# A change to a kernel

A Trainium2 kernel in raw Bass. Each change is traced through the code before it is run; then its result is given, and at the end why.

## The inputs

From the reference program:

~~~python
kernel_name = 'mk_decoder_preln_d4_seqx_r8_b63dd3'
~~~

The reference program's inputs, by name, type and shape:

~~~text
x: float32 [8, 128, 128]
ctx_1024: float32 [8, 128, 128]
mask_Bx1xSxS2_ik1: int32 [8, 1, 128, 128]
L0_attn_Wi: float32 [128, 128]
L0_attn_Wf: float32 [128, 128]
L0_attn_Wg: float32 [128, 128]
L0_attn_Wo: float32 [128, 128]
L0_attn_ni: float32 [128]
L0_attn_nf: float32 [128]
L0_attn_ng: float32 [128]
L0_attn_no: float32 [128]
L0_attn_nout: float32 [128]
L0_xattn_Wq: float32 [128, 128]
L0_xattn_Wk: float32 [128, 128]
L0_xattn_Wv: float32 [128, 128]
L0_xattn_Wo: float32 [128, 128]
L0_xattn_q_norm_w: float32 [8]
L0_xattn_k_norm_w: float32 [8]
L0_ffn_Wg: float32 [128, 8]
L0_ffn_bg: float32 [8]
L0_ffn_We: float32 [8, 128, 128]
L0_ffn_be: float32 [8, 128]
L1_attn_WQ: float32 [128, 128]
L1_attn_WK: float32 [128, 128]
L1_attn_WV: float32 [128, 128]
L1_attn_WO: float32 [128, 128]
L1_xattn_Wq: float32 [128, 128]
L1_xattn_bq: float32 [128]
L1_xattn_Wkv: float32 [128, 256]
L1_xattn_bkv: float32 [256]
L1_xattn_Wo: float32 [128, 128]
L1_xattn_bo: float32 [128]
L1_ffn_Wg: float32 [128, 6]
L1_ffn_bg: float32 [6]
L1_ffn_W1: float32 [6, 128, 256]
L1_ffn_b1: float32 [6, 256]
L1_ffn_W2: float32 [6, 256, 128]
L1_ffn_b2: float32 [6, 128]
L2_attn_Wq: float32 [128, 128]
L2_attn_Wk: float32 [128, 128]
L2_attn_Wv: float32 [128, 128]
L2_attn_Wo: float32 [128, 128]
L2_attn_omega: float32 [128, 64]
L2_attn_W1: float32 [128, 512]
L2_attn_b1: float32 [512]
L2_attn_W2: float32 [512, 128]
L2_attn_b2: float32 [128]
L2_attn_gamma: float32 [128]
L2_attn_beta: float32 [128]
L2_xattn_Wq: float32 [128, 128]
L2_xattn_bq: float32 [128]
L2_xattn_Wk: float32 [128, 128]
L2_xattn_bk: float32 [128]
L2_xattn_Wv: float32 [128, 128]
L2_xattn_bv: float32 [128]
L2_xattn_Wo: float32 [128, 128]
L2_xattn_bo: float32 [128]
L2_ffn_gate_w: float32 [16, 128]
L2_ffn_w_gate: float32 [16, 128, 64]
L2_ffn_w_up: float32 [16, 128, 64]
L2_ffn_w_down: float32 [16, 64, 128]
L2_ffn_sw_gate: float32 [128, 64]
L2_ffn_sw_up: float32 [128, 64]
L2_ffn_sw_down: float32 [64, 128]
L3_attn_W_KQV: float32 [384, 128]
L3_attn_W_O: float32 [128, 128]
L3_xattn_Wk: float32 [128, 128]
L3_xattn_Wv: float32 [128, 128]
L3_xattn_bv: float32 [128]
L3_xattn_Wq: float32 [128, 128]
L3_xattn_bq: float32 [128]
L3_xattn_Wo: float32 [128, 128]
L3_xattn_bo: float32 [128]
L3_ffn_routing_token: float32 [128]
L3_ffn_light_gamma: float32 [128]
L3_ffn_light_w1: float32 [128, 64]
L3_ffn_light_b1: float32 [64]
L3_ffn_light_w2: float32 [64, 128]
L3_ffn_light_b2: float32 [128]
L3_ffn_heavy_gamma: float32 [128]
L3_ffn_heavy_w1: float32 [128, 512]
L3_ffn_heavy_b1: float32 [512]
L3_ffn_heavy_w2: float32 [512, 128]
L3_ffn_heavy_b2: float32 [128]
~~~

## The kernel

This version passes the check below. Parts that the changes do not touch are left out, as marked.

~~~python
from contextlib import ExitStack
import numpy as np
import concourse.bass as bass
from concourse import mybir
F32 = mybir.dt.float32
BF16 = mybir.dt.bfloat16
I32 = mybir.dt.int32
ALU = mybir.AluOpType
ACT = mybir.ActivationFunctionType
AX = mybir.AxisListType
P = 128
B = 8
GB = 4
GROUPS = B // GB
W4 = GB * P
H = 16
# ... lines 17 to 22 left out
MH, MD = 2, 64
# ... lines 24 to 52 left out
CONSTS = [("ident", P), ("heads", HG), ("c0", HD), ("s0", HD), ("c3", HD), ("s3", HD), ("keepT", P), ("tri", E0 * E0), ("ident3", E2)]
BCONSTS = [("identb", P), ("causalb", P), ("alibi0", H * P), ("alibi1", H // 2 * P), ("alibi2", H // 2 * P)]
def offsets(plan):
    at, out = 0, {}
# ... lines 57 to 66 left out
def weave(*programs):
    at = [next(p, None) for p in programs]
    while any(a is not None for a in at):
        i = min((a, i) for i, a in enumerate(at) if a is not None)[1]
        at[i] = next(programs[i], None)
def build(nc, x_d, ctx_d, mask_d, w_d, r_d, c_d, k_d, b_d, out_d, marks):
    stack = ExitStack()
    known = dict(marks)
    def sb(name, shape, dt=F32):
        return stack.enter_context(nc.sbuf_tensor(name, shape, dt))
    wt = sb("wt", [P, NW])
    rowt = sb("rowt", [P, NR])
    colt = sb("colt", [P, NC])
    kt = sb("kt", [P, NK])
    bt = sb("bt", [P, NB], BF16)
    ones = sb("ones", [P, P])
# ... lines 83 to 88 stand in the diff
    wtmp = sb("wtmp", [P, 4 * P])
    cw = [sb(f"cw{n}", [P, HD]) for n in range(2)]
    sw = [sb(f"sw{n}", [P, HD]) for n in range(2)]
    gwT = sb("gwT", [P, E2])
    gwn = sb("gwn", [E2, P])
    gsc = sb("gsc", [E2, 2])
    pairs = sb("pairs", [3 * E2, E2 * HE2], BF16)
    rt_s = sb("rt_s", [P, B])
    rt_r = sb("rt_r", [B, P])
    rt_b, rt_e, rt_k = sb("rt_b", [B, P]), sb("rt_e", [B, P]), sb("rt_k", [B, P])
    rt_u = sb("rt_u", [B, 2])
    rt_f = sb("rt_f", [P, B])
    class Tiles:
        def __init__(self, g):
            def own(name, shape, dt=F32):
                return sb(f"{name}{g}", shape, dt)
            self.x = own("x", [P, GB, P])
            self.xn = own("xn", [P, GB, P])
            self.xnT = own("xnT", [P, W4])
# ... lines 108 to 112 left out
            self.pr = big[:, 0:4 * W4].rearrange("p (h k) -> p h k", k=P)
            self.PT = big[:, 4 * W4:8 * W4].rearrange("p (h k) -> p h k", k=P)
            self.hid = big[:, :].rearrange("p (n c) -> p n c", c=W4)
            self.ta, self.tb = self.PT[:, 0:12, :], self.PT[:, 12:16, :]
            self.s12, self.s12b, self.deq = own("s12", [P, 12]), own("s12b", [P, 12]), own("deq", [P, 12])
            self.ndeq = own("ndeq", [P, 4])
            self.s4, self.s4b = own("s4", [P, 8]), own("s4b", [P, 8])
            self.sq = own("sq", [P, 3, GB])
            self.v2, self.y2 = (own(n, [P, 2 * GB * H]) for n in ("v2", "y2"))
            qk = own("qk", [P, 2 * W4])
            self.QT, self.KT = qk[:, 0:W4], qk[:, W4:2 * W4]
            self.qT3 = qk[:, :].bitcast(BF16)[:, 0:3 * W4].rearrange("p (j n) -> p j n", j=3)
# ... lines 125 to 141 left out
    tiles = [Tiles(g) for g in range(GROUPS)]
    ps = stack.enter_context(nc.psum_tensor("ps", [P, 8 * 512], F32))
    def banks_of(g):
        def bank(i, n=1):
            return ps[:, (4 * g + i) * 512:(4 * g + i + n) * 512]
# ... lines 147 to 149 left out
    EARLIER = (all_banks[:, 1:4, :], all_banks[:, 4:7, :])
    VALUES = tuple(all_banks[:, k, :] for k in (0, 7))
# ... lines 152 to 155 left out
    def w(name, rows=P):
        at, n = WOFF[name]
        return wt[0:rows, at:at + n]
    def row(name, rows=P):
        at, n = ROFF[name]
# ... lines 161 to 164 left out
        at, n = KOFF[name]
# ... lines 166 to 168 left out
    ident = const("ident")
    def bconst(name):
        at, n = BOFF[name]
# ... lines 172 to 175 left out
    loaded = {n: stack.enter_context(nc.semaphore(f"loaded_{n}"))
# ... lines 177 to 188 left out
        def step(self, name=None):
            n = self.count[self.sem] = self.count.get(self.sem, 0) + 1
            if name is not None:
                marks[self.group, f"{self.layer}.{name}"] = (self.sem, n)
            return semaphores[self.sem], 1
        def at(self, name, group=None):
            g = None if name.startswith("pre.") else self.group if group is None else group
            sem, n = known.get((g, name), ("pre_vector", 1))
            return semaphores[sem], n
        def last(self, back=0):
            return semaphores[self.sem], self.count[self.sem] - back
# ... lines 200 to 212 left out
    def _(sp):
        def load_weights(l):
            at = WOFF[WPLAN[l][0][0]][0]
            n = sum(c for _, c in WPLAN[l])
            sp.dma_start(wt[:, at:at + n], w_d[:, at:at + n]).then_inc(loaded[l], 16)
        sp.dma_start(tiles[0].x[:, :, :], x_d[0:GB, :, :].rearrange("b p d -> p b d")).then_inc(loaded["x0"], 16)
        sp.dma_start(tiles[1].x[:, :, :], x_d[GB:B, :, :].rearrange("b p d -> p b d")).then_inc(loaded["x1"], 16)
        sp.dma_start(rowt[:, :], r_d.to_broadcast([P, NR])).then_inc(loaded["rows"], 16)
# ... lines 221 to 327 left out
    def _(pe):
        def mm(out, lhsT, rhs, start=True, stop=True, **k):
            return pe.matmul(out, lhsT, rhs, start=start, stop=stop, **k)
        p = Steps("tensor")
        p.begin("pre")
        pe.wait_ge(loaded["consts"], 32)
        def program(g):
            s, t, bank = Steps("tensor", g), tiles[g], banks_of(g)
            x, xn, xnT, ctxT, QT, KT, pr, PT, hid = t.x, t.xn, t.xnT, t.ctxT, t.QT, t.KT, t.pr, t.PT, t.hid
            def seq(bk, b):
                return bank(bk)[:, b * P:(b + 1) * P]
# ... lines 339 to 342 left out
            def project_rows(bk, srcT, weight, name):
                for b in range(GB):
                    ins = mm(seq(bk, b), srcT[:, b * P:(b + 1) * P], weight)
                ins.then_inc(*s.step(name))
            def project_cols(bk, srcT, weight, name):
                mm(bank(bk), weight, srcT[:, :]).then_inc(*s.step(name))
            def attend(n, l):
# ... lines 350 to 359 left out
                def masked(u):
                    if 2 * u + g >= 3:
                        pe.wait_ge(*s.at(f"{l}.exp{(2 * u + g - 3) // 2}", 1 - g))
                    elif u:
                        pe.wait_ge(*s.at(f"{l}.QT", 1))
# ... lines 365 to 374 left out
                def turned(u):
# ... lines 376 to 378 left out
                    ins.then_inc(*s.step(f"T{u}"))
                def weighted(u):
# ... lines 381 to 387 left out
                    ins.then_inc(*s.step(f"O{u}"))
# ... lines 389 to 394 left out
                pe.wait_ge(*s.at(f"{l}.KT"))
                pe.wait_ge(*s.at(f"{l}.vaug"))
                if l == "L1x":
                    pe.wait_ge(loaded["alibi"], 16)
# ... lines 399 to 401 left out
                if l in ("L1x", "L2x"):
                    yield n, 4
                    pe.wait_ge(*s.at(f"{l}.xnT"))
                    project_cols(0, xnT, w(f"{l}_wq"), "q")
                yield n, 20
                pe.wait_ge(*s.at(f"{l}.QT"))
# ... lines 408 to 425 left out
            def out_proj(n, l, weight):
                yield n, 130
                pe.wait_ge(*s.at(f"{l}.co{GB - 1}"))
                turn_rows(3 * g, t.co, "coTp")
                yield n, 131
                pe.wait_ge(*s.at(f"{l}.coT"))
                project_rows(3 - 3 * g, t.coT, weight, "y")
            def gates(bk, weight, n):
                for b in range(GB):
                    ins = mm(bank(bk)[:, b * n:(b + 1) * n], xnT[:, b * P:(b + 1) * P], weight)
# ... lines 436 to 440 left out
            def turn_gates(n, l, k):
                yield n, 12
                pe.wait_ge(*s.at(f"{l}.gw"))
                for b in range(GB):
                    ins = pe.transpose(bank(3)[0:k, b * P:(b + 1) * P], t.gw[:, b, 0:k], ident)
                ins.then_inc(*s.step("gwTp"))
            def gate_bias(n, l, k, bias, phase):
                yield n, phase
                pe.wait_ge(*s.at(f"{l}.gwT"))
                for b in range(GB):
                    ins = mm(seq(3, b), t.gwTT[0:k, b * P:(b + 1) * P], bias)
                ins.then_inc(*s.step("gb"))
            for n, l in enumerate(LAYERS[1:STAGES + 1]):
                s.begin(l)
                if l != "L0a":
                    yield n, 0
                    if g == 0:
                        pe.wait_ge(loaded[l], 16)
                if l in ("L0x", "L1x", "L2x", "L3x"):
                    if l == "L0x":
                        pe.wait_ge(*s.at("L0a.kraw"))
# ... lines 462 to 467 stand in the diff
                    turn_rows(3, xn, "xnTp")
                if l == "L0a":
                    yield n, 2
                    pe.wait_ge(loaded[f"ctx{g}"], 16)
                    turn_rows(3, t.cin, "cTp")
                    yield n, 4
                    pe.wait_ge(*s.at("L0a.q3"))
                    pe.wait_ge(*s.at("L0a.q3a"))
                    for j in range(3):
                        for b in range(GB):
                            ins = pe.transpose(seq(j, b), t.ta[:, j * GB + b, :], ident)
                    ins.then_inc(*s.step("q3Tp"))
                    if g == 0:
# ... lines 481 to 483 left out
                        mm(ps[:, 7 * 512:7 * 512 + 4], ones[:, :], wabs[:, :]).then_inc(*p.step("wsum"))
# ... lines 485 to 487 left out
                    for j in range(3):
                        for b in range(GB):
                            ins = mm(seq(j, b), t.qT3[:, j, b * P:(b + 1) * P], wtern[:, j * P:(j + 1) * P])
                    ins.then_inc(*s.step("ifg"))
                    if g == GROUPS - 1:
                        yield n, 7
                        pe.wait_ge(*p.at("pre.gwn"))
                        pe.transpose(bank(3)[:, 0:E2], gwn[:, :], ident[0:E2, 0:E2]).then_inc(*p.step("gwTp"))
                    yield n, 12.5
                    pe.wait_ge(*s.at("L0a.ctxT"))
                    if g == 0:
                        pe.wait_ge(loaded["L0x"], 16)
                    pe.wait_ge(*s.at("L0a.ms1"))
                    project_rows(2, ctxT, w("L0x_wk"), "k")
# ... lines 502 to 512 left out
                if l in ("L0x", "L3a"):
                    yield n, 4
                    pe.wait_ge(*s.at(f"{l}.xnT"))
# ... lines 516 to 533 left out
                if l == "L1a":
                    yield n, 4
                    pe.wait_ge(*s.at("L1a.xnT"))
# ... lines 537 to 545 left out
                if l == "L0f":
                    yield n, 4
                    pe.wait_ge(*s.at("L0f.xnT"))
                    gates(3, w("L0f_wg"), E0)
                    for e in range(E0):
# ... lines 551 to 553 left out
                        for b in range(GB):
                            ins = mm(seq(e % 3, b), xnT[:, b * P:(b + 1) * P], w("L0f_we")[:, e * P:(e + 1) * P])
# ... lines 556 to 560 left out
                if l == "L1f":
                    yield n, 4
                    pe.wait_ge(*s.at("L1f.xnT"))
                    gates(3, w("L1f_wg"), E1)
                    def hidden(e):
                        for c in range(2):
# ... lines 567 to 569 left out
                            mm(bank(c), w("L1f_w1")[:, k * P:(k + 1) * P], xnT[:, :]).then_inc(*s.step(f"a{k}"))
# ... lines 571 to 574 left out
                    for e in range(E1):
                        yield n, 20 + 4 * e
                        if e + 1 < E1:
                            hidden(e + 1)
                        yield n, 22 + 4 * e
                        pe.wait_ge(*s.at(f"L1f.h{2 * e + 1}"))
                        if e:
                            pe.wait_ge(*s.at(f"L1f.x{e - 1}.{GB - 1}"))
                        for b in range(GB):
                            for c in range(2):
                                ins = mm(seq(2, b), hid[:, 2 * (e % 2) + c, b * P:(b + 1) * P],
# ... lines 586 to 622 stand in the diff
                        ins.then_inc(*s.step(f"O{h}"))
                    yield n, 24
                    pe.wait_ge(*s.at("L2a.co3"))
                    turn_rows(2, t.co, "coTp")
                    yield n, 26
                    pe.wait_ge(*s.at("L2a.coT"))
                    project_rows(3, t.coT, w("L2a_wo"), "y")
                    yield n, 32
                    pe.wait_ge(*s.at("L2a.hn"))
                    turn_rows(2, t.tc, "hTp")
                    yield n, 34
                    pe.wait_ge(*s.at("L2a.hT"))
                    for c in range(4):
                        mm(bank(c), w("L2a_w1")[:, c * P:(c + 1) * P], KT).then_inc(*s.step(f"f{c}"))
                    yield n, 36
                    pe.wait_ge(*s.at("L2a.g3"))
                    for b in range(GB):
                        for c in range(4):
                            ins = mm(seq(0, b), hid[:, c, b * P:(b + 1) * P], w("L2a_w2")[:, c * P:(c + 1) * P], start=c == 0, stop=c == 3)
                    ins.then_inc(*s.step("y2"))
                if l == "L2f":
                    yield n, 4
                    pe.wait_ge(*s.at("L2f.xnT"))
                    gates(3, gwT[:, :], E2)
                    def gate_up(c):
# ... lines 648 to 650 left out
                        mm(bank(0)[0:r, :], w("L2f_wg")[:, c * P:(c + 1) * P] if c < 8 else w("L2f_sg"), xnT[:, :]).then_inc(*s.step(f"g{c}"))
                        mm(bank(1)[0:r, :], w("L2f_wu")[:, c * P:(c + 1) * P] if c < 8 else w("L2f_su"), xnT[:, :]).then_inc(*s.step(f"u{c}"))
# ... lines 653 to 663 left out
                    for c in range(10):
                        yield n, 20 + 4 * c
                        if c < 8:
                            if c:
                                pe.wait_ge(*s.at(f"L2f.act{c - 1}"))
                            mm(bank(2), pairs[:, c * P:(c + 1) * P], t.gwsT[:, :]).then_inc(*s.step(f"spread{c}"))
# ... lines 670 to 680 left out
                if l == "L3x":
                    yield n, 4
                    pe.wait_ge(*s.at("L3x.xnT"))
                    project_cols(0, xnT, w("L3x_wq"), "q")
                    yield n, 6
                    pe.wait_ge(*s.at("L3x.QT"))
                    pe.wait_ge(*s.at("L3x.KT"))
# ... lines 688 to 695 left out
                    pe.wait_ge(*s.at("L3x.PT"))
                    for b in range(GB):
                        ins = mm(seq(1, b), t.tc[:, b, :], PT[:, b, :])
                    ins.then_inc(*s.step("O"))
# ... lines 700 to 702 left out
                if l == "L3f":
                    if g == GROUPS - 1:
# ... lines 705 to 707 left out
                        pe.transpose(bank(2)[0:B, 0:P], rt_s[:, :], ident).then_inc(*s.step("sT"))
# ... lines 709 to 714 left out
                    mm(bank(0)[0:HE2, :], w("L3f_lw1"), QT).then_inc(*s.step("a0"))
                    if g == GROUPS - 1:
                        pe.wait_ge(*s.at("L3f.smin"))
                    for c in range(4):
# ... lines 719 to 721 left out
                        mm(bank((c + 1) % 4), w("L3f_hw1")[:, c * P:(c + 1) * P], KT).then_inc(*s.step(f"a{c + 1}"))
# ... lines 723 to 730 left out
                    for b in range(GB):
                        if g == GROUPS - 1 and b == 2:
                            pe.wait_ge(*s.at("L3f.f"))
                            pe.transpose(banks_of(0)(3)[:, 0:B], rt_e[:, :], ident[0:B, 0:B]).then_inc(*s.step("fT"))
# ... lines 735 to 740 left out
    def _(act):
        p = Steps("scalar")
        act.wait_ge(loaded["rows"], 32)
        act.wait_ge(loaded["consts"], 32)
        act.wait_ge(*p.at("pre.vv"))
        def program(g):
            s, t, bank = Steps("scalar", g), tiles[g], banks_of(g)
            QT, KT, pr, PT, hid, tc = t.QT, t.KT, t.pr, t.PT, t.hid, t.tc
            def read(out, src, need, name):
                act.wait_ge(*s.at(f"{s.layer}.{need}"))
                act.activation(out, src, ACT.Copy).then_inc(*s.step(name))
            def rounded(k, name):
                act.wait_ge(*s.at(f"L0a.{name}_s"))
                for i in range(k - k // 3, k):
                    act.activation(t.ta[:, i, :], t.ta[:, i, :], ACT.Identity, scale=t.s12b[:, i:i + 1], bias=magic[:, 0:1]).then_inc(*s.step(name + "a"))
            def logarithm(m, need):
                part = slice(m * GB * H, (m + 1) * GB * H)
                act.wait_ge(*s.at(need))
                act.activation(t.y2[:, part], t.v2[:, part], ACT.Ln, bias=tiny[:, 0:1], scale=1.0 / HD).then_inc(*s.step("log"))
            def inverse_root(m, name):
                part = slice(m * GB * H, (m + 1) * GB * H)
                act.wait_ge(*s.last())
                act.activation(t.y2[:, part], t.y2[:, part], ACT.Exp, scale=-0.5).then_inc(*s.step(name))
            def values():
                act.wait_ge(*s.at(f"{s.layer}.v"))
                V = bank(2).rearrange("p (b h d) -> p b h d", b=GB, h=H)
                act.activation(t.vaug[:, :, :, 0:HD], V, ACT.Copy).then_inc(*s.step("vaug"))
            def attend(n, l):
                for u in range(UNITS):
                    yield n, beat(g, u, 4)
                    act.wait_ge(*s.at(f"{l}.T{u}"))
                    if u >= 2:
                        act.wait_ge(*s.at(f"{l}.O{u - 2}"))
                    half = PT[:, (u % 2) * HH:(u % 2 + 1) * HH, :].rearrange("p (i j) k -> p i j k", i=2)
                    act.activation(half, heads_of(pair(g, u)), ACT.Exp, scale=SCALES[l]).then_inc(*s.step(f"exp{u}"))
# ... lines 776 to 782 left out
            def weighted_out(b, l):
                read(t.ot[b], VALUES[g], f"O{2 * b + 1}", f"OT{b}")
            for n, l in enumerate(LAYERS[1:STAGES + 1]):
                s.begin(l)
                if l in ("L1x", "L2x", "L3x"):
                    yield n, 1
                    act.wait_ge(*s.at(f"{l}.k"))
                    if l == "L3x":
                        act.activation(KT, bank(1), ACT.Copy).then_inc(*s.step("KT"))
                    else:
                        act.activation(KT, bank(1), ACT.Identity, bias=col(f"{l}_bk")).then_inc(*s.step("KT"))
                if l == "L0x":
                    yield n, 0.2
                    logarithm(1, "L0a.kv")
                    yield n, 0.4
# ... lines 798 to 803 stand in the diff
                if l == "L0a":
                    read(t.ctxT[:, :], bank(3), "cTp", "ctxT")
                    yield n, 3
                    rounded(12, "q3")
                    yield n, 4.5
                    act.wait_ge(*s.at("L0a.q3Tp"))
                    act.activation(t.qT3, bank(0, 3).rearrange("p (j n) -> p j n", j=3), ACT.Identity, bias=magic[:, 1:2]).then_inc(*s.step("q3i"))
                    yield n, 7
                    act.wait_ge(*s.at("L0a.ndeq"))
                    act.wait_ge(*s.at("L0a.ifg"))
                    for b in range(GB):
                        act.activation(tc[:, b, :], bank(1)[:, b * P:(b + 1) * P], ACT.Exp, scale=t.ndeq[:, b:b + 1]).then_inc(*s.step("ef"))
# ... lines 816 to 824 left out
                    act.activation(tc[:, :, :], tc[:, :, :], ACT.Exp, scale=-float(P)).then_inc(*s.step("f128"))
# ... lines 826 to 852 left out
                if l in ("L1a", "L1x", "L2x"):
                    yield n, 5
                    act.wait_ge(*s.at(f"{l}.q"))
                    if l == "L1a":
                        act.activation(QT, bank(0), ACT.Copy).then_inc(*s.step("QT"))
                    else:
                        act.activation(QT, bank(0), ACT.Identity, bias=col(f"{l}_bq")).then_inc(*s.step("QT"))
                    if l == "L1a":
                        read(KT, bank(1), "k", "KT")
# ... lines 862 to 876 left out
                if l == "L0f":
                    act.wait_ge(*s.at("L0f.gw"))
                    for e in range(0, E0, 2):
# ... lines 880 to 884 left out
                        for b in range(GB):
                            act.activation(hid[:, e // 2, b * P:(b + 1) * P], bank(e % 3)[:, b * P:(b + 1) * P], ACT.Copy,
                                           scale=t.gw[:, b, e:e + 1]).then_inc(*s.step(f"x{e}.{b}"))
                if l == "L1f":
                    for i in range(2, 2 * E1):
                        e, c = divmod(i, 2)
                        yield n, 16 + 4 * e
                        act.wait_ge(*s.at(f"L1f.a{i}"))
                        if e >= 2:
                            act.wait_ge(*s.at(f"L1f.e{e - 2}"))
# ... lines 895 to 913 stand in the diff
                    yield n, 33
                    act.wait_ge(*s.at("L2a.hTp"))
                    act.activation(KT, bank(2), ACT.Identity, bias=col("beta"), scale=col("gamma")).then_inc(*s.step("hT"))
                    yield n, 35
                    for c in range(4):
                        act.wait_ge(*s.at(f"L2a.f{c}"))
                        act.activation(hid[:, c, :], bank(c), ACT.Relu, bias=col("L2a_b1", c)).then_inc(*s.step(f"g{c}"))
                if l == "L2f":
                    yield n, 6
                    act.wait_ge(*s.at("L2f.lgs"))
                    act.activation(t.lgm[:, :, :], t.lgm[:, :, :], ACT.Exp, scale=-1.0).then_inc(*s.step("lge"))
# ... lines 925 to 932 left out
                if l == "L3x":
                    yield n, 5
                    act.wait_ge(*s.at("L3x.q"))
                    act.activation(QT, bank(0), ACT.Identity, bias=col("L3x_bq")).then_inc(*s.step("QT"))
                    yield n, 8
                    act.wait_ge(*s.at("L3x.sub"))
                    act.activation(pr[:, 0:GB, :], pr[:, 0:GB, :], ACT.Exp, scale=float(P) ** -0.5).then_inc(*s.step("exp"))
                    yield n, 11
                    read(PT[:, 0:GB, :], four(bank(0)), "Tp", "PT")
                    yield n, 13
                    read(t.coT[:, :], bank(1), "O", "coT")
                if l == "L3f":
# ... lines 945 to 947 left out
                    for b in range(GB):
                        act.activation(tc[:, b, :], t.xn[:, b, :], ACT.Copy, scale=t.s4b[:, b:b + 1]).then_inc(*s.step("xr"))
# ... lines 950 to 955 left out
                    act.activation(QT, bank(3), ACT.Copy, scale=col("L3f_lg")).then_inc(*s.step("lT"))
                    act.activation(KT, bank(3), ACT.Copy, scale=col("L3f_hg")).then_inc(*s.step("hT"))
# ... lines 958 to 969 left out
    def _(dve):
        def wide(v, n=P):
            return v.unsqueeze(2).to_broadcast([P, v.shape[1], n])
# ... lines 973 to 977 left out
        def ternary():
            dve.wait_ge(loaded["L0a"], 16)
            wv = w("L0a_w").rearrange("p (m n) -> p m n", m=4)
            dve.tensor_reduce(wabs[:, :], wv, AX.X, ALU.add, apply_absolute_value=True).then_inc(*p.step("wabs"))
# ... lines 982 to 985 left out
            dve.reciprocal(wrec[:, :], wmean[:, :]).then_inc(*p.step())
            dve.wait_ge(*p.last())
            wtv = wtmp[:, :].rearrange("p (m n) -> p m n", m=4)
            for m in range(4):
                dve.tensor_scalar(wtv[:, m, :], wv[:, m, :], wrec[:, m:m + 1], MAGIC, ALU.mult, ALU.add).then_inc(*p.step())
# ... lines 991 to 994 left out
        def gate_norm():
# ... lines 996 to 998 left out
            dve.tensor_reduce(gsc[:, 0:1], gwn[:, :], AX.X, ALU.add).then_inc(*p.step())
# ... lines 1000 to 1006 left out
            dve.tensor_copy(pairs[:, :].rearrange("p (e k) -> p e k", e=E2),
                            const("ident3")[0:3 * E2, :].unsqueeze(2).to_broadcast([3 * E2, E2, HE2])).then_inc(*p.step("pairs"))
# ... lines 1009 to 1012 left out
        def program(g):
            s, t, bank = Steps("vector", g), tiles[g], banks_of(g)
            x, xn, tc, td, ta, tb, s4, s4b, s12, s12b, deq = t.x, t.xn, t.tc, t.td, t.ta, t.tb, t.s4, t.s4b, t.s12, t.s12b, t.deq
            pr, PT, hid, lg, lgm, sel, gw, gt, eq, qT3 = t.pr, t.PT, t.hid, t.lg, t.lgm, t.sel, t.gw, t.gt, t.eq, t.qT3
            def variance(src, eps, name):
                for b in range(GB):
                    dve.bn_stats(t.st[:, b, :], src[:, b, :]).then_inc(*s.step())
# ... lines 1020 to 1023 left out
                dve.tensor_scalar(t.ve[:, :], t.mv[:, :, 1], eps, None, ALU.add).then_inc(*s.step(name))
            def square_norm(mul, add, op):
                dve.wait_ge(*s.at(f"{s.layer}.var_r"))
                dve.tensor_tensor(s4[:, 0:GB], t.rs[:, :], t.rs[:, :], ALU.mult).then_inc(*s.step())
                dve.wait_ge(*s.last())
                dve.tensor_tensor(s4[:, 0:GB], s4[:, 0:GB], t.mv[:, :, 1], ALU.mult).then_inc(*s.step())
                dve.wait_ge(*s.last())
                dve.tensor_scalar(s4[:, 0:GB], s4[:, 0:GB], mul, add, ALU.mult, op).then_inc(*s.step("ms"))
            def squares(src):
                for b in range(GB):
                    dve.scalar_tensor_tensor(tb[:, b, :], src[:, b, :], 1.0, src[:, b, :], ALU.mult, ALU.mult,
                                             accum_out=s4[:, b:b + 1]).then_inc(*s.step())
                dve.wait_ge(*s.last())
            def mean_square(src, eps, name):
                squares(src)
                dve.tensor_scalar(s4[:, 0:GB], s4[:, 0:GB], 1.0 / P, eps, ALU.mult, ALU.add).then_inc(*s.step(name))
            def by_rms(dst, src, weight=None):
                for b in range(GB):
                    if weight is None:
                        dve.tensor_scalar(dst[:, b, :], src[:, b, :], s4b[:, b:b + 1], None, ALU.mult).then_inc(*s.step())
                    else:
                        dve.scalar_tensor_tensor(dst[:, b, :], src[:, b, :], s4b[:, b:b + 1], row(weight), ALU.mult, ALU.mult).then_inc(*s.step())
# ... lines 1046 to 1076 left out
            def attend(n, l):
                def normal():
                    dve.wait_ge(*s.at(f"{l}.OR{GB - 2}"))
                    O = EARLIER[g].rearrange("p b (h d) -> p b h d", h=H)
# ... lines 1081 to 1084 left out
                def normal_last():
                    dve.wait_ge(*s.at(f"{l}.OR{GB - 1}"))
                    O = VALUES[g].rearrange("p (h d) -> p h d", h=H)
# ... lines 1088 to 1117 left out
            def add(n, l, bk, need="y", name="x", phase=200):
# ... lines 1119 to 1178 left out
            for n, l in enumerate(LAYERS[1:STAGES + 1]):
# ... lines 1180 to 1188 left out
                if l == "L0a":
# ... lines 1190 to 1193 left out
                    dve.wait_ge(loaded["rows"], 32)
                    for j, nm in enumerate(("ni", "nf", "ng")):
                        dve.tensor_tensor(ta[:, j * GB:(j + 1) * GB, :], xn[:, :, :], over(row(nm)), ALU.mult).then_inc(*s.step())
# ... lines 1197 to 1201 left out
                    dve.tensor_tensor(each, each, over(s4b[:, 0:GB], 3), ALU.mult).then_inc(*s.step())
# ... lines 1203 to 1230 left out
                    for square, total, name in ((tb, inner, "i2"), (ta[:, GB:2 * GB, :], outer, "u2")):
                        dve.wait_ge(*s.at(f"L0a.{name}"))
                        dve.tensor_reduce(total, square, AX.X, ALU.add).then_inc(*s.step())
                    if g == 0:
                        dve.wait_ge(loaded["mask0"], 16)
                        dve.wait_ge(loaded["mask1"], 16)
# ... lines 1237 to 1239 left out
                    for b in range(GB):
                        dve.scalar_tensor_tensor(tc[:, b, :], tc[:, b, :], 1.0, bank(2)[:, b * P:(b + 1) * P], ALU.subtract, ALU.mult,
                                                 accum_out=s4[:, GB + b:GB + b + 1]).then_inc(*s.step())
                    f, var = s4[:, GB:2 * GB], s4[:, 0:GB]
                    def variance_of(total, eps, name):
# ... lines 1245 to 1249 left out
                        dve.tensor_scalar(var, var, eps, None, ALU.add).then_inc(*s.step(name))
# ... lines 1251 to 1257 left out
                    dve.tensor_tensor(f, f, s4b[:, 0:GB], ALU.mult).then_inc(*s.step())
# ... lines 1259 to 1264 left out
                    dve.tensor_tensor(f, f, s4b[:, 0:GB], ALU.mult).then_inc(*s.step())
# ... lines 1266 to 1277 left out
                    for b in range(GB):
                        dve.scalar_tensor_tensor(x[:, b, :], bank(1)[:, b * P:(b + 1) * P], deq[:, b:b + 1], x[:, b, :],
                                                 ALU.mult, ALU.add).then_inc(*s.step("x"))
                    dve.wait_ge(*s.last())
                if l == "L0x":
                    def rotate_keys():
                        raw = ta[:, GB:2 * GB, :].rearrange("p b (h d) -> p (b h) d", h=H)
                        dve.wait_ge(*s.at("L0x.kroot"))
                        dve.tensor_tensor(raw, td[:, :, :].rearrange("p b (h d) -> p (b h) d", h=H),
                                          wide(t.y2[:, GB * H:2 * GB * H], HD), ALU.mult).then_inc(*s.step())
# ... lines 1288 to 1299 left out
                    dve.tensor_tensor(new, new, wide(t.y2[:, 0:GB * H], HD), ALU.mult).then_inc(*s.step("qrot"))
# ... lines 1301 to 1308 left out
                    rotate(bank(0).rearrange("p (h d) -> p h d", d=HD), const("c3"), const("s3"), tc, "qrot", "pair")
                if l in ("L0x", "L1a", "L1x", "L2x", "L3a"):
                    yield from attend(n, l)
                    yield from add(n, l, 3 - 3 * g)
                if l == "L0f":
                    yield from top2(n, l, E0, "bg0")
                    yield from mix(n, l, range(1, E0, 2), [e % 3 for e in range(E0)], lambda e: 21 + 4 * e)
                if l == "L1f":
# ... lines 1317 to 1348 stand in the diff
                    dve.wait_ge(*s.last())
                    variance(tc, 1e6, "var2")
                    yield n, 31
                    dve.wait_ge(*s.at("L2a.var2_r"))
                    for b in range(GB):
                        dve.tensor_scalar(tc[:, b, :], tc[:, b, :], t.mv[:, b, 0:1], t.rs[:, b:b + 1], ALU.subtract, ALU.mult).then_inc(*s.step("hn"))
                    yield from add(n, l, 0, "y2")
                if l == "L2f":
                    yield n, 2
                    square_norm(float(P), 1e-24, ALU.max)
# ... lines 1359 to 1361 left out
                    dve.tensor_tensor(lgm[:, :, :], bank(3)[:, 0:GB * E2].rearrange("p (b e) -> p b e", b=GB),
                                      wide(s4b[:, 0:GB], E2), ALU.mult).then_inc(*s.step("lgs"))
# ... lines 1364 to 1375 left out
                    dve.tensor_scalar(lg[:, :, :], lgm[:, :, :], 1.0, None, ALU.add).then_inc(*s.step())
                    dve.wait_ge(*s.last())
                    dve.reciprocal(lgm[:, :, :], lg[:, :, :]).then_inc(*s.step())
# ... lines 1379 to 1384 left out
                    dve.tensor_reduce(s4[:, 0:GB], t.m8[:, :, :], AX.X, ALU.add).then_inc(*s.step())
                    dve.wait_ge(*s.last())
                    dve.scalar_tensor_tensor(gw[:, :, :], sel[:, :, :], 0.0, lgm[:, :, :], ALU.is_lt, ALU.mult).then_inc(*s.step())
                    dve.reciprocal(s4b[:, 0:GB], s4[:, 0:GB]).then_inc(*s.step())
                    dve.wait_ge(*s.last())
                    dve.tensor_tensor(gw[:, :, :], gw[:, :, :], wide(s4b[:, 0:GB], E2), ALU.mult).then_inc(*s.step())
# ... lines 1391 to 1410 left out
                if l == "L3x":
                    yield n, 3
                    dve.wait_ge(*s.at("L3x.v"))
                    dve.tensor_tensor(tc[:, :, :], four(bank(2)), over(row("L3x_bv")), ALU.add).then_inc(*s.step("V"))
# ... lines 1415 to 1417 left out
                    dve.tensor_reduce(s4[:, 0:GB], S, AX.X, ALU.max).then_inc(*s.step())
                    dve.wait_ge(*s.last())
                    dve.tensor_tensor(pr[:, 0:GB, :], S, wide(s4[:, 0:GB]), ALU.subtract).then_inc(*s.step("sub"))
                    yield n, 9
                    dve.wait_ge(*s.at("L3x.exp"))
                    dve.tensor_reduce(s4[:, 0:GB], pr[:, 0:GB, :], AX.X, ALU.add).then_inc(*s.step())
                    dve.wait_ge(*s.last())
                    dve.reciprocal(s4b[:, 0:GB], s4[:, 0:GB]).then_inc(*s.step())
                    dve.wait_ge(*s.last())
                    for b in range(GB):
                        dve.tensor_scalar(pr[:, b, :], pr[:, b, :], s4b[:, b:b + 1], None, ALU.mult).then_inc(*s.step("p"))
                    yield from add(n, l, 2)
                if l == "L3f":
# ... lines 1431 to 1437 left out
                    if g == GROUPS - 1:
# ... lines 1439 to 1441 left out
                        dve.memset(rt_u[:, 0:1], float(P) / PICKED).then_inc(descent, 1)
# ... lines 1443 to 1455 left out
                        dve.reciprocal(rt_u[:, 0:1], rt_u[:, 1:2]).then_inc(*s.step())
# ... lines 1457 to 1459 left out
                        dve.tensor_scalar(rt_r[:, :], rt_b[:, :], -1.0, 1.0, ALU.mult, ALU.add).then_inc(*s.step())
                        dve.wait_ge(*s.last())
                        dve.tensor_tensor(rt_e[:, :], rt_b[:, :], rt_r[:, :], ALU.add).then_inc(*s.step("f"))
# ... lines 1463 to 1469 left out
                    for b in range(GB):
                        dve.scalar_tensor_tensor(x[:, b, :], bank(2)[:, b * P:(b + 1) * P], rt_f[:, g * GB + b:g * GB + b + 1], tc[:, b, :],
                                                 ALU.mult, ALU.add).then_inc(*s.step("x"))
        weave(*(program(g) for g in range(GROUPS)))
    stack.close()
def constants():
    f = np.float32
    k = np.zeros((P, NK), f)
    def put(name, v):
        k[:, KOFF[name][0]:KOFF[name][0] + KOFF[name][1]] = v
# ... lines 1480 to 1507 left out
    left = (bias.astype(np.float64) * np.sqrt(float(HD))).astype(f)
    for part, some in enumerate((slice(None), slice(1, None, 2), slice(1, None, 2))):
# ... lines 1510 to 1513 left out
def pack(a):
    f = np.float32
    w = np.zeros((P, NW), f)
    def put(name, v):
        at, n = WOFF[name]
        w[0:v.shape[0], at:at + n] = v
    put("L0a_w", np.concatenate([a[f"L0_attn_W{c}"].T for c in "ifgo"], axis=1))
# ... lines 1521 to 1527 stand in the diff
    put("L1x_wk", a["L1_xattn_Wkv"][:, :P])
    put("L1x_wv", a["L1_xattn_Wkv"][:, P:])
    put("L1x_wo", a["L1_xattn_Wo"])
    put("L0f_wg", a["L0_ffn_Wg"])
    put("L0f_we", a["L0_ffn_We"].transpose(1, 0, 2).reshape(P, -1))
    put("L0f_be", a["L0_ffn_be"])
    put("L1f_wg", a["L1_ffn_Wg"])
# ... lines 1535 to 1537 left out
    put("L2a_om", np.concatenate([a["L2_attn_omega"].T] * MH, axis=0))
# ... lines 1539 to 1548 left out
    put("L3a_wk", kqv[0:P].T)
    put("L3a_wq", kqv[P:2 * P].T)
    put("L3a_wv", kqv[2 * P:].T)
    put("L3a_wo", a["L3_attn_W_O"].T)
# ... lines 1553 to 1568 left out
        at, n = COFF[name]
# ... lines 1570 to 1588 left out
~~~

## The check

Each version is built for the chip and then run in the instruction-level simulator with its race detector on. The run must end, and the outputs must be finite and agree with the reference within bounds. A version can fail by a data race, a semaphore race, a deadlock, NaN or inf, wrong values, a read of memory that it has not written, or a refusal by the build. The simulator fills memory that was never written with NaN and refuses most reads of bytes that still belong to an earlier tile.

## Change 1, to the kernel above

~~~diff
--- before.py
+++ after.py
@@ -83,6 +83,7 @@
     negh = sb("negh", [P, GB])
     magic = sb("magic", [P, 2])
     tiny = sb("tiny", [P, 1])
+    zw = sb("zw", [P, 2 * MH * P])
     wtern = sb("wtern", [P, 4 * P], BF16)
     wabs, wmean, wrec = sb("wabs", [P, 4]), sb("wmean", [P, 4]), sb("wrec", [P, 4])
     wsc = sb("wsc", [P, 4])
@@ -462,6 +463,14 @@
                     else:
                         project_cols(1, ctxT, w(f"{l}_wk"), "k")
                     project_rows(2, ctxT, w(f"{l}_wv"), "v")
+                if l == "L2a" and g == 0:
+                    yield n, 0.5
+                    pe.wait_ge(loaded["L2a"], 16)
+                    for m in range(2):
+                        for h in range(MH):
+                            r = slice(MD * h, MD * h + MD)
+                            ins = mm(seq(0, 2 * m + h), w(f"L2a_w{'qk'[m]}")[r, :], w("L2a_om")[r, :], tile_position=(MD * h, 0))
+                    ins.then_inc(*s.step("zwp"))
                 if l not in ("L0a", "L3f"):
                     yield n, 2
                     pe.wait_ge(*s.at(f"{l}.xn"))
@@ -586,37 +595,34 @@
                                          w("L1f_w2")[:, (2 * e + c) * P:(2 * e + c + 1) * P], start=c == 0, stop=c == 1)
                         ins.then_inc(*s.step(f"e{e}"))
                 if l == "L2a":
+                    def features(m, b):
+                        return bank(2 * m, 2)[:, MH * b * P:MH * (b + 1) * P]
                     yield n, 4
+                    pe.wait_ge(*s.at("L2a.zw", 0))
                     pe.wait_ge(*s.at("L2a.xnT"))
-                    project_cols(0, xnT, w("L2a_wq"), "q")
-                    project_cols(1, xnT, w("L2a_wk"), "k")
-                    project_rows(2, xnT, w("L2a_wv"), "v")
-                    for m, src in enumerate((QT, KT)):
-                        yield n, 6 + 2 * m
-                        pe.wait_ge(*s.at(f"L2a.{'QK'[m]}T"))
-                        pe.wait_ge(*s.at("L2a.v1"))
-                        for h in range(MH):
-                            r = slice(MD * h, MD * h + MD)
-                            for b in range(GB):
-                                ins = mm(seq(2 - 2 * m + h, b), src[r, b * P:(b + 1) * P], w("L2a_om")[r, :],
-                                         tile_position=(MD * h, 0))
+                    for m in range(2):
+                        for b in range(GB):
+                            ins = mm(features(m, b), xnT[:, b * P:(b + 1) * P], zw[:, m * MH * P:(m + 1) * MH * P])
                         ins.then_inc(*s.step(f"z{m}"))
+                    yield n, 8
+                    pe.wait_ge(*s.at("L2a.zs0"))
+                    project_rows(0, xnT, w("L2a_wv"), "v")
+                    yield n, 14 + 3 * g
+                    pe.wait_ge(*s.at("L2a.v1"))
                     for m in range(2):
-                        yield n, 14 + 2 * m
                         pe.wait_ge(*s.at(f"L2a.phi{m}"))
-                        for h in range(MH):
-                            for b in range(GB):
-                                ins = pe.transpose(seq(2 - 2 * m + h, b), pr[:, 8 * m + GB * h + b, :], ident)
+                        for i in range(MH * GB):
+                            ins = pe.transpose(bank(2 * m, 2)[:, i * P:(i + 1) * P], pr[:, 8 * m + i, :], ident)
                         ins.then_inc(*s.step(f"phiTp{m}"))
-                    yield n, 18
+                    yield n, 16 + 5 * g
                     pe.wait_ge(*s.at("L2a.phiT0"))
                     pe.wait_ge(*s.at("L2a.phiT1"))
                     for h in range(MH):
                         for b in range(GB):
-                            ins = mm(seq(2 + h, b), PT[:, 8 + GB * h + b, :], PT[:, GB * h + b, :])
+                            ins = mm(seq(2 + h, b), PT[:, 8 + MH * b + h, :], PT[:, MH * b + h, :])
                         ins.then_inc(*s.step(f"A{h}"))
+                    yield n, 20 + 3 * g
                     for h in range(MH):
-                        yield n, 20 + h
                         pe.wait_ge(*s.at(f"L2a.Am{h}"))
                         for b in range(GB):
                             ins = mm(bank(h)[:, b * (MD + 1):(b + 1) * (MD + 1)], pr[:, GB * h + b, :], t.vv[:, b, h, :])
@@ -798,6 +804,10 @@
                     inverse_root(1, "kroot")
                     yield n, 1
                     values()
+                if l == "L2a" and g == 0:
+                    yield n, 0.5
+                    act.wait_ge(*s.at("L2a.zwp"))
+                    act.activation(zw[:, :], bank(0), ACT.Copy, scale=float(MD) ** -0.25).then_inc(*s.step("zw"))
                 yield n, 2
                 if l not in ("L0a", "L3f"):
                     read(t.xnT[:, :], bank(3), "xnTp", "xnT")
@@ -895,19 +905,17 @@
                         act.activation(hid[:, 2 * (e % 2) + c, :], bank(c), ACT.Gelu, bias=col("L1f_b1", i)).then_inc(*s.step(f"h{i}"))
                 if l == "L2a":
                     yield n, 5
-                    for m, (dst, nm) in enumerate(((QT, "q"), (KT, "k"))):
-                        act.wait_ge(*s.at(f"L2a.{nm}"))
-                        act.activation(dst, bank(m), ACT.Copy, scale=float(MD) ** -0.25).then_inc(*s.step(nm.upper() + "T"))
-                    act.wait_ge(*s.at("L2a.v"))
-                    act.activation(t.vv[:, :, :, 0:MD], bank(2).rearrange("p (b h d) -> p b h d", b=GB, h=MH), ACT.Copy).then_inc(*s.step("v1"))
                     for m in range(2):
-                        yield n, 10 + m
+                        yield n, 10 + 2 * g + m + (3 if g == 1 and m == 1 else 0)
                         act.wait_ge(*s.at(f"L2a.zs{m}"))
                         act.activation(pr[:, 8 * m:8 * m + 8, :], pr[:, 8 * m:8 * m + 8, :], ACT.Exp).then_inc(*s.step(f"ze{m}"))
+                        if m == 0:
+                            act.wait_ge(*s.at("L2a.v"))
+                            act.activation(t.vv[:, :, :, 0:MD], bank(0).rearrange("p (b h d) -> p b h d", b=GB, h=MH), ACT.Copy).then_inc(*s.step("v1"))
+                    yield n, 15 + 3 * g
                     for m in range(2):
-                        yield n, 15 + 2 * m
                         act.wait_ge(*s.at(f"L2a.phiTp{m}"))
-                        act.activation(PT[:, 8 * m:8 * m + 8, :], bank(2 - 2 * m, 2).rearrange("p (h k) -> p h k", k=P), ACT.Copy)\
+                        act.activation(PT[:, 8 * m:8 * m + 8, :], bank(2 * m, 2).rearrange("p (h k) -> p h k", k=P), ACT.Copy)\
                            .then_inc(*s.step(f"phiT{m}"))
                     yield n, 25
                     read(t.coT[:, :], bank(2), "coTp", "coT")
@@ -1317,32 +1325,34 @@
                     yield from top2(n, l, E1, "bg1")
                     yield from mix(n, l, range(E1), [2] * E1, lambda e: 23 + 4 * e)
                 if l == "L2a":
+                    def feature(m):
+                        dve.wait_ge(*s.at(f"L2a.ze{m}"))
+                        dve.tensor_scalar(pr[:, 8 * m:8 * m + 8, :], pr[:, 8 * m:8 * m + 8, :], float(P) ** -0.5, 1e-6, ALU.mult, ALU.add).then_inc(*s.step(f"phi{m}"))
                     for m in range(2):
-                        yield n, 7 + 2 * m
+                        yield n, 7 + 2 * g + m + (1 if g == 1 and m == 1 else 0)
                         dve.wait_ge(*s.at(f"L2a.z{m}"))
-                        Z = bank(2 - 2 * m, 2).rearrange("p (h k) -> p h k", k=P)
+                        Z = bank(2 * m, 2).rearrange("p (h k) -> p h k", k=P)
                         dve.tensor_reduce(s4[:, :], Z, AX.X, ALU.max).then_inc(*s.step())
                         dve.wait_ge(*s.last())
                         dve.tensor_tensor(pr[:, 8 * m:8 * m + 8, :], Z, wide(s4[:, :]), ALU.subtract).then_inc(*s.step(f"zs{m}"))
                         dve.wait_ge(*s.last())
+                    yield n, 10 + 2 * g
                     for m in range(2):
-                        yield n, 12 + m
-                        dve.wait_ge(*s.at(f"L2a.ze{m}"))
-                        dve.tensor_scalar(pr[:, 8 * m:8 * m + 8, :], pr[:, 8 * m:8 * m + 8, :], float(P) ** -0.5, 1e-6, ALU.mult, ALU.add).then_inc(*s.step(f"phi{m}"))
+                        feature(m)
+                    yield n, 19 + 3 * g
                     for h in range(MH):
-                        yield n, 19 + h
                         dve.wait_ge(*s.at(f"L2a.A{h}"))
                         dve.tensor_tensor(pr[:, GB * h:GB * h + GB, :], four(bank(2 + h)), over(const("keepT")), ALU.mult).then_inc(*s.step(f"Am{h}"))
-                    for h in range(MH):
-                        yield n, 22 + h
-                        dve.wait_ge(*s.at(f"L2a.O{h}"))
-                        O = bank(h)[:, 0:GB * (MD + 1)].rearrange("p (b d) -> p b d", b=GB)
-                        dve.tensor_scalar(s4[:, 0:GB], O[:, :, MD], 1e-6, None, ALU.add).then_inc(*s.step())
-                        dve.wait_ge(*s.last())
-                        dve.reciprocal(s4b[:, 0:GB], s4[:, 0:GB]).then_inc(*s.step())
-                        dve.wait_ge(*s.last())
-                        dve.tensor_tensor(t.co[:, :, h * MD:(h + 1) * MD], O[:, :, 0:MD], wide(s4b[:, 0:GB], MD), ALU.mult).then_inc(*s.step("co3"))
-                        dve.wait_ge(*s.last())
+                    yield n, 21 + 3 * g
+                    dve.wait_ge(*s.at(f"L2a.O{MH - 1}"))
+                    O = bank(0, MH).rearrange("p (h c) -> p h c", h=MH)[:, :, 0:GB * (MD + 1)].rearrange("p h (b d) -> p h b d", b=GB)
+                    ends, inverse = (v[:, 0:MH * GB].rearrange("p (h b) -> p h b", h=MH) for v in (s4, s4b))
+                    dve.tensor_scalar(ends, O[:, :, :, MD], 1e-6, None, ALU.add).then_inc(*s.step())
+                    dve.wait_ge(*s.last())
+                    dve.reciprocal(s4b[:, 0:MH * GB], s4[:, 0:MH * GB]).then_inc(*s.step())
+                    dve.wait_ge(*s.last())
+                    dve.tensor_tensor(t.co[:, :, :].rearrange("p b (h d) -> p h b d", h=MH), O[:, :, :, 0:MD],
+                                      inverse.unsqueeze(3).to_broadcast([P, MH, GB, MD]), ALU.mult).then_inc(*s.step("co3"))
                     yield n, 27
                     dve.wait_ge(*s.at("L2a.y"))
                     dve.tensor_tensor(tc[:, :, :], four(bank(3)), xn[:, :, :], ALU.add).then_inc(*s.step())
@@ -1521,7 +1531,7 @@
     for l, pre, t in (("L0x", "L0_xattn_W", True), ("L2x", "L2_xattn_W", True), ("L3x", "L3_xattn_W", True), ("L2a", "L2_attn_W", False)):
         for c in "qkvo":
             v = a[pre + c]
-            put(f"{l}_w{c}", v.T if t else v)
+            put(f"{l}_w{c}", v.T if t or (l == "L2a" and c in "qk") else v)
     for c in "qkvo":
         put(f"L1a_w{c}", a["L1_attn_W" + c.upper()])
     put("L1x_wq", a["L1_xattn_Wq"])
~~~

### Trace

1. Hunks in order.
- H1: new SBUF tensor `zw`, [128, 2·2·128 = 512] fp32.
- H2 (PE, L2a, g = 0): four new matmuls `w("L2a_wq"/"wk")[r, :]` × `w("L2a_om")[r, :]` into `seq(0, 2*m+h)`, `tile_position=(64h, 0)`; mark `zwp`.
- H3 (PE, L2a): q/k projections removed; features come from `xnT` × `zw` into `bank(2m, 2)`; v moves to bank 0; transposes and A matmuls re-indexed; waits and phases moved.
- H4 (ACT, g = 0): copy `bank(0)` → `zw` with scale 64^-0.25; mark `zw`.
- H5 (ACT): QT/KT copies removed; `vv` copy reads bank 0 after `ze0`; `phiT` reads `bank(2m, 2)`.
- H6 (DVE): Z read from `bank(2m, 2)`; normalisation merged over both heads; phases moved.
- H7 (host): `L2a_wq`, `L2a_wk` packed transposed.

2. H1 and H7. `zw` adds 512 × 4 = 2048 bytes per partition; the total cannot be formed from the printed lines. The old path computed q = xn·Wq and z_h = 64^-0.25 · q[:, r]·om[r, :]. The new `zw` block is lhsT.T @ rhs with lhsT = Wq.T[r, :] (64 × 128), which gives Wq[:, r]·om[r, :], 128 × 128. Scaled once by H4, xn·zw equals the old z_h. The algebra holds.

3. H2, loop by hand. For g = 0, `bank(0)` is `ps[:, 0:512]`, physical bank 0.
- m=0, h=0: columns 0:128, operand partitions 0–63, tile (0, 0).
- m=0, h=1: columns 128:256, operand partitions 64–127, tile (64, 0).
- m=1, h=0: columns 256:384, tile (0, 0).
- m=1, h=1: columns 384:512, tile (64, 0).
Each output has M = 128, so each covers partitions 0–127, all four quadrants of bank 0. All use `start=True, stop=True`, nothing accumulates, so clearing written-bits does no harm. Operands are fp32 SBUF, the output is PSUM, and the tile row matches the operands' start partition: legal.

4. Question: are consecutive matmuls of step 3 kept apart? The only wait is `pe.wait_ge(loaded["L2a"], 16)` before the loop, and the only increment is on the last one, `ins.then_inc(*s.step("zwp"))`. Neighbours alternate between row tile 0 and row tile 64. The Trainium skill, "TensorE: Matmul & The Clock Gate", states that matmuls on different row groups run concurrently, starting a few nanoseconds apart, though they start and end in program order. Program order therefore does not separate their writes in time. The Trainium skill, "PSUM — Partial Sum Buffer", states that different row tiles cannot use one bank at the same time, that software has to synchronise them, and that two such writes into one bank and quadrant raised the collision error at four or more fp32 columns per matmul. Here each has 128 columns. The removed code wrote `seq(2 - 2 * m + h, b)`: h = 0 to bank 2 or 0, h = 1 to bank 3 or 1, one bank per row tile. The new index `seq(0, 2 * m + h)` moves h from the bank into the column offset. The first two matmuls, columns 0:128 from tile (0, 0) and 128:256 from tile (64, 0), write bank 0 with nothing between them: a PSUM bank conflict, on every schedule.

5. H2, earlier users of bank 0. In L1x `project_cols(0, xnT, ..., "q")` writes it and ACT reads it; `out_proj` uses `turn_rows(3 * g, ...)`, bank 0 for g = 0, read before `coT`, which PE waits on. The order of `LAYERS`, and so which layer precedes L2a, is left out. H2 stands before `pe.wait_ge(*s.at(f"{l}.xn"))`, so it has no wait on the previous layer's readers beyond those PE already passed. The other group's `attend` also uses `pair(g, u)` across both groups' banks, partly in lines left out. This point stays open.

6. H4 and the `zw` readers. ACT waits `L2a.zwp` (group 0, PE semaphore), reads bank 0, writes all 512 columns of `zw`. Both groups wait `s.at("L2a.zw", 0)` before the feature matmuls, which also orders group 0's overwrite of bank 0 after ACT's read. In weave order PE issues H2 at (n, 0.5), and ACT's (n, 0.5) precedes its `xnT` read at (n, 2), which depends on PE's later `xnTp`; no cycle.

7. H3 features. `features(m, b)` = columns 256b:256(b+1) of `bank(2m, 2)`: b=0 → 0:256, b=1 → 256:512, b=2 → 512:768, b=3 → 768:1024. None crosses a bank edge. Slot index is now 2b + h. For m = 1, banks 2–3 are written; bank 3 held `xnTp`, and `pe.wait_ge(L2a.xnT)` covers ACT's read. These are full-array matmuls in one tile.

8. v in bank 0. PE waits `zs0`, the subtract that is DVE's last read of banks 0–1, then `project_rows(0, ...)`. DVE meanwhile reads banks 2–3 for m = 1, a different bank. ACT waits `L2a.v`, copies to `vv`, marks `v1`. PE waits `v1` before transposing into banks 0–1. `phi1` follows `ze1`, which follows `zs1`, so banks 2–3 are free for m = 1.

9. Transposes and A. i = 0..7 writes column block i of `bank(2m, 2)` from `pr[:, 8m + i]`. ACT copies into `PT[:, 8m:8m+8]` after `phiTp{m}`; while it reads banks 0–1, PE writes 2–3. A: h=0, b=0 → `PT[8]`, `PT[0]`; h=1, b=3 → `PT[15]`, `PT[7]`, consistent with 2b + h. Both `phiT` waits precede the writes to banks 2–3. `Am{h}` overwrites `pr[:, 4h:4h+4]` after `A{h}`, later than all transposes that read `pr`.

10. H6 tail. `O1` is the last matmul; matmuls end in program order, so it covers `O0`. O view: [P, 2, 4, 65], 260 columns per bank. `s4`, `s4b` are [P, 8], index h·4 + b on both sides. Waits on `s.last()` separate the three ops. The final op has three free dims and one PSUM input. The trailing `s.last()` wait is removed; the next write of `s4b` in this group lies behind `L2a.y`, which follows `co3` through PE.

11. Phases. Group 0: PE z (4), DVE zs (7, 8), PE v (8), ACT ze (10, 11), DVE phi (10), PE transposes (14), ACT (15), PE A (16), DVE Am (19), PE O (20), DVE (21). Group 1: DVE zs (9, 11), ACT ze (12, 16), DVE phi (12), PE (17), ACT (18), PE A (21), DVE Am (22), PE O (23). DVE blocks at g1 phase 12 on `ze1`, ACT phase 16, which sits after ACT g0 phase 15. That needs PE g0 phase 14, which needs `phi` g0 (DVE 10, already issued), `v1` (ACT 10) and PE g1 phase 8, waiting on `zs0` g1 (DVE 9). All precede the block, so no cycle forms.

12. Weighing. Values, indices and waits of H3–H7 close on printed lines. The open point of step 5 is only possible. The fault of step 4 is certain: four unsynchronised matmuls from row tiles 0 and 64 write the same bank and quadrants at the start of L2a. The forecast is failure by a PSUM bank conflict at the second `zwp` matmul.

Verdict before the run: it fails with a data race (chance of passing: 14 in 100).

### Result

The version failed with a data race.

~~~text
PsumBankConflict: PSUM bank conflict (core 0): PE WRITE(ps) and the earlier PE WRITE(ps) both use PSUM bank 0, partitions 0-31, and nothing orders them: the earlier instruction is PE instruction #1579 and engine PE is only synchronized with PE instructions through #1562. PSUM collision: two Tensor Engine matmuls from different row tiles (stationary operands at SBUF partitions 0 and 64, tiling mode 64x128) write the same PSUM bank quadrant (partitions 0-127 and 0-127) without ordering. The PE array runs different row tiles of one tiling mode concurrently; on trn2 this is NRT error 1004 (PSUM_COLLISION) at 4 or more fp32 columns per matmul and silently wrong sums at 1-2 columns.
Prior Instruction I-2232 :  PE Matmult wait:S[loaded_L2a]>=16 out=[dt.float32@ps_set:[[4096, 128], [1, 128]]] in=[dt.float32@wt_set+7054:[[14286, 64], [1, 128]], dt.float32@wt_set+6542:[[14286, 64], [1, 128]]] start_tensor_calc=True stop_tensor_calc=True tile_size=(64, 128) tile_position=(0, 0) 
Current Instruction I-2233 :  PE Matmult out=[dt.float32@ps_set+128:[[4096, 128], [1, 128]]] in=[dt.float32@wt_set+921358:[[14286, 64], [1, 128]], dt.float32@wt_set+920846:[[14286, 64], [1, 128]]] start_tensor_calc=True stop_tensor_calc=True tile_size=(64, 128) tile_position=(64, 0) 
~~~

## Trying a fix

Step 4 found this fault. I-2232, tile (0, 0), writes `ps` at offset 0 and I-2233, tile (64, 0), at offset 128, both in bank 0. Grouping by `h` leaves one change of row tile, needing one completion wait; bank use and the layout of `zw` stay unchanged.

~~~diff
--- before.py
+++ after.py
@@ -467,9 +467,11 @@
                     yield n, 0.5
                     pe.wait_ge(loaded["L2a"], 16)
-                    for m in range(2):
-                        for h in range(MH):
+                    for h in range(MH):
+                        if h:
+                            pe.wait_ge(*s.last())
+                        for m in range(2):
                             r = slice(MD * h, MD * h + MD)
                             ins = mm(seq(0, 2 * m + h), w(f"L2a_w{'qk'[m]}")[r, :], w("L2a_om")[r, :], tile_position=(MD * h, 0))
-                    ins.then_inc(*s.step("zwp"))
+                        ins.then_inc(*s.step("zwp"))
                 if l not in ("L0a", "L3f"):
                     yield n, 2
~~~

Both matmuls of tile (0, 0) complete before the first of tile (64, 0) starts, and the two within each tile need only queue order. The mark `zwp` keeps its last count, so ACT still waits for all four blocks. One PE increment is added, already issued before its wait, so no cycle forms. The main risk is a second fault hidden behind the first in the re-indexed features, the merged normalisation or the new phases; the printed lines show none. Chance of passing: 86 in 100.

The patched version passed the check.

The run confirms the cause and the patch; the patched version was not run on a chip. The wait on `s.last()` cures the fault and orders no more than one bank for both row tiles requires. It gives up the overlap of the `h = 0` and `h = 1` matmuls. Another place to mend is the index `seq(0, 2 * m + h)` together with the ACT copy that reads `bank(0)`, one bank per head.

## Why change 1 failed

The rule comes from the Trainium skill, "PSUM — Partial Sum Buffer": matmuls from different row tiles of one tiling mode must not write one bank and quadrant unless a wait or an explicit drain orders them. Disjoint columns do not help. The removed row-tiled loop gave each head its own bank, and that protected it. By the skill page, a chip would raise PSUM_COLLISION, status 1004, since 128 columns exceed the threshold of 4 (not run on a chip).

The trace in hindsight. Step 4 decided it, on the columns and tiles counted in step 3. Step 5 left open the earlier users of bank 0, which lie partly in left-out lines. The patched version adds no wait against them and still writes bank 0, and the checker finds no fault in it. The space total that step 2 could not form is settled: the version with `zw` builds.

To carry over. When a change packs the outputs of row-tiled matmuls (`tile_position` with different rows) into PSUM, compute the bank and the quadrants for each row tile. Where their outputs share a quadrant, different row tiles of one tiling mode need different banks, or a wait or an explicit drain between them; different columns and program order on TensorE are not enough.
